# A change to a kernel

A Trainium2 kernel in raw Bass. Each change is traced through the code before it is run; then its result is given, and at the end why.

## The inputs

From the reference program:

~~~python
kernel_name = 'mk_gnn_preln_d2_gnn_r32_9a9099'
~~~

The reference program's inputs, by name, type and shape:

~~~text
x: float32 [50000, 128]
src: int32 [100000]
dst: int32 [100000]
edge_attr_64: float32 [1650000, 64]
L0_gnn_Wl1: float32 [128, 128]
L0_gnn_bl1: float32 [128]
L0_gnn_Wr1: float32 [128, 128]
L0_gnn_Wlh: float32 [2, 128, 128]
L0_gnn_blh: float32 [2, 128]
L0_gnn_Wrh: float32 [2, 128, 128]
L1_gnn_W: float32 [128, 128]
L1_gnn_att_src: float32 [128]
L1_gnn_att_dst: float32 [128]
L1_gnn_bias: float32 [128]
L1_gnn_We: float32 [64, 128]
L1_gnn_be: float32 [128]
~~~

## The kernel

This version passes the check below. Parts that the changes do not touch are left out, as marked.

~~~python
import concourse.bass as bass
from concourse import mybir
from contextlib import ExitStack
F32 = mybir.dt.float32
BF16 = mybir.dt.bfloat16
I32 = mybir.dt.int32
ALU = mybir.AluOpType
ACT = mybir.ActivationFunctionType
AX = mybir.AxisListType
P = 128
N = 50000
E = 100000
D = 128
TILE = 2 * P
NG = -(-N // TILE)
NPAD = NG * TILE
TAIL = N - (NG - 1) * TILE
BEYOND = 1 << 20
NW = 3
SG = 4
NSG = NG // SG
SW = 2 * SG + 1
NWIN = NSG * SW
CH = 5
RUN = CH * P
BAND = [0, 0, 1, 1, 1]
HALF = NG // 2
UNROLL = 12
WRING = UNROLL // SG * SW
MRING = SW
RING = 4
DEEP = 12
GRING = UNROLL // SG
NRING = 6
NT = -(-N // P)
NE = -(-E // P)
TAIL_T = N - (NT - 1) * P
NAT_P, NAT = 125, 800
CW = 132
FAR = float(1 << 18)
NOWHERE = -1000.0
BIG = 2.0 ** 126
CUT = 2.0 ** 100
LAYERS = 3
EP = (E // (RUN + 1) + 2) * (RUN + 1)
class Step:
# ... lines 47 to 56 left out
        self.there = i is not None or 0 <= off < NG
# ... lines 58 to 63 left out
    def at(self, d):
        return Step(self.i, self.off + d)
    def uses(self, ring):
        return self.off // ring if self.i is None else (UNROLL // ring) * self.i + self.off // ring
def steps(eng, late, body):
    for t in range(NG + late):
        body(Step(None, t))
def ahead(s, d):
    return [s.at(k) for k in range(d + 1)] if s.i is None and s.t == 0 else [s.at(d)]
def in_phase(q):
    return NG // DEEP + (q < NG % DEEP)
def gathered(q):
    return NW if q % SG == 0 else NW - 1
def columns(n):
    return (P, P + P) if n == 0 else (0, P) if n == SW - 1 else (0, TILE)
def wait(eng, sem, value):
    if not isinstance(value, int) or value > 0:
        eng.wait_ge(sem, value)
class Count:
    def __init__(self, sem):
        self.sem, self.base, self.per, self.i, self.n = sem, 0, 0, 0, 0
    def begin(self, per, i):
        self.per, self.i, self.n = per, i, 0
    def inc(self, instruction, by=1):
        instruction.then_inc(self.sem, by)
        self.n += by
    def now(self):
        return self.at(self.n)
    def at(self, n):
        return self.i * self.per + (self.base + n)
    def end(self, steps):
        assert self.n == self.per, (self.n, self.per)
        self.base += self.per * steps
def build(nc, x, src, dst, wl1, bl1, wr1, wlh, blh, wrh, w_gat, att_s, att_d, bias, out):
    ctx = ExitStack()
    with ctx:
        def sb(name, shape, dt=F32):
            return ctx.enter_context(nc.sbuf_tensor(name, shape, dt))
        def sem(name):
            return ctx.enter_context(nc.semaphore(name))
        tab = [nc.dram_tensor(f"tab{i}", [2 * NPAD, D], F32).ap() for i in range(2)]
        gen_h = nc.dram_tensor("gen_h", [NT * P, CW], F32).ap()
        gen_s = nc.dram_tensor("gen_s", [NT * P, CW], F32).ap()
        edges = [nc.dram_tensor(f"edges{i}", [EP], I32).ap() for i in range(2)]
        tab_c = nc.dram_tensor("tab_c", [NPAD, CW], F32).ap()
        x1_d = nc.dram_tensor("x1_d", [NPAD, D], F32).ap()
# ... lines 110 to 142 left out
        w_valid = [cmp_m[0:HALF, 0:RUN], cmp_n[0:HALF, 0:RUN]]
        w_int = sb("w_int", [HALF, 2, RUN], I32)
        qty = sb("qty", [HALF, 4, RUN])
        extra = sb("extra", [HALF, 1])
# ... lines 147 to 149 left out
        zero4 = sb("zero4", [HALF, 4])
        odd_i = sb("odd_i", [HALF, 1], I32)
        even = sb("even", [HALF, 1])
        carry = sb("carry", [HALF, 1])
        shift_m = sb("shift_m", [HALF, HALF])
        off_h = sb("off_h", [HALF, 2, 2])
        step_h = sb("step_h", [HALF, 2])
        stat = sb("stat", [P, 8])
        stat_sb = sb("stat_sb", [1, 8])
        flag_f = sb("flag_f", [1, 8])
        flag = sb("flag", [1, 1], I32)
        place = sb("place", [P, NG, CH])
        vals = sb("vals", [P, NG, CH, 4], BF16)
        cmask = sb("cmask", [P, 2, CH, TILE], BF16)
        placed = sb("placed", [P, NWIN, 4])
        idx = sb("idx", [P, NWIN], I32)
        dcol = sb("dcol", [P, NWIN])
        empty = sb("empty", [P, NWIN])
        ibuf = sb("ibuf", [P, GRING, SW], I32)
        rows = sb("rows", [P, WRING, CW])
        sage = sb("sage", [P, 26 * D * 2])
        own = sage[:, 0:2048].rearrange("p (r j d) -> p r j d", r=RING, j=2)
        xin = sb("xin", [P, RING, 2, D])
        mask = sb("mask", [P, MRING, TILE])
        gu = sage[:, 2048:4096].rearrange("p (r j d) -> p r j d", r=RING, j=2)
        h = sage[:, 4096:4608].rearrange("p (b d) -> p b d", b=2)
        h_t = sage[:, 4608:5120].rearrange("p (b d) -> p b d", b=2)
        act = sage[:, 5120:5376].rearrange("p (j d) -> p j d", j=2)
        zed = sage[:, 5376:5632].rearrange("p (j d) -> p j d", j=2)
        x1 = sage[:, 5632:6144].rearrange("p (b j d) -> p b j d", b=2, j=2)
        x1b = sage[:, 6144:6656].rearrange("p (b j d) -> p b j d", b=2, j=2)
        early = gu[0:HALF, :, :, :].rearrange("p r j d -> p (r j d)")
        w_hi = early[:, 0:RUN]
        w_d = early[:, RUN:3 * RUN].rearrange("p (q e) -> p q e", q=2)
        cnt = sb("cnt", [P, 2])
        inv = sb("inv", [P, NG, 2])
        bst = sb("bst", [P, 2, 6])
# ... lines 187 to 189 left out
        nmr = sb("nmr", [P, 2, 2])
        own_c = sb("own_c", [P, DEEP, 2, CW])
        cut = sb("cut", [P, WRING, TILE], BF16)
        prob = sage[:, 0:2304].rearrange("p (w n) -> p w n", w=SW)
        node_of = sage[:, 2304:3840].bitcast(BF16).rearrange("p (r e) -> p r e", r=NRING)
        x1c = sage[:, 3840:5376].rearrange("p (r j d) -> p r j d", r=NRING, j=2)
# ... lines 196 to 226 left out
        g1 = sb("g1", [P, 8])
        w_idx = sb("w_idx", [P, 1], I32)
        g_x = sb("g_x", [P, D])
        g_x1 = sb("g_x1", [P, D])
        g_x1b = sb("g_x1b", [P, D])
        g_h = sb("g_h", [P, D])
        g_t = sb("g_t", [P, 2 * P])
        g_st = sb("g_st", [P, 6])
        g_mv = sb("g_mv", [P, 2])
        g_out = sb("g_out", [P, D])
        bank = [ctx.enter_context(nc.psum_tensor(f"bank{i}", [P, 512], F32)) for i in range(8)]
        ps_agg = [bank[0], bank[1]]
        ps_t = [bank[2], bank[3]]
        ps_g = [bank[4], bank[5]]
        ps_u = [bank[6], bank[7]]
        ps_place = [bank[0], bank[1], bank[0]]
        ps_z = [bank[0], bank[1]]
        ps_e = bank[2]
        ps_o = bank[4:8]
        def pair(bk, w=D, stride=D):
            return bk[:, 0:2 * stride].rearrange("p (j w) -> p j w", j=2)[:, :, 0:w]
        names = ("const_g const_v prep_v prep_p prep_ld nat_ld nxt_ld wt_ld row_ld run_ld "
                 "wt_ps wt_cp first_ps idx_g cm_done pl_ps pl_cp prep_end "
                 "x_ld0 x_ld1 x_ld2 x_ld3 own_ld0 own_ld1 own_ld2 own_ld3 ibuf_cp mask_done agg_done cnt_v inv_v "
                 "z_v h_v ln_v ln_a rs_v nmr_v h_a tr_done ht_cp dense_done g_cp u_cp st0 st1 st2 "
                 "st3 x1_v x1b_v stx0 stx1 "
                 "one_v turn cl0 cl1 cl2 cl3 cl4 cl5 cl6 cl7 cl8 cl9 cl10 cl11 cx0 cx1 cx2 cx3 cx4 cx5 cut_v sc_a zm_done "
                 "mx_v mt_a ad_a fs_v pf_a br_done hs_v pr_a t1_v "
                 "pv_done res_v cd_v bn_v out0 out1 zrow flag_v flag_ps wg_cp flag_rdy "
                 "ge_ld0 ge_rows0 ge_st0 ge_ld1 ge_rows1 ge_st1 ge_ld2 ge_rows2 ge_st2 ge_ld3 ge_rows3 ge_st3 "
                 "gn_ld0 gn_st0 gn_ld1 gn_st1 gn_ld2 gn_st2 gn_ld3 gn_st3 gn_ld4 gn_st4 ge_v ge_a ge_m gn_v gn_a "
                 "gn_m low_g edge_st prep_seq turn_v turn_s chain_v chain_ps shift_g").split()
        S = {n: sem(n) for n in names}
        row_ld = [sem(f"row_ld{q}") for q in range(DEEP)]
        def rows_there(eng, g, ph):
            eng.wait_ge(row_ld[g.q], 16 * gathered(g.q) * ((ph - 1) * in_phase(g.q) + g.uses(DEEP) + 1))
        block = ctx.enter_context(nc.Block())
        def tab_rows(t, p):
            return tab[p][bass.ds(t * (2 * TILE), 2 * TILE), :].rearrange("(j p r) d -> p j (r d)", j=2, r=2)
        def node_rows(a, t):
            return a[bass.ds(t * TILE, TILE), :].rearrange("(j p) d -> p j d", j=2)
        def sync_program(eng):
            wt = S["wt_ld"]
# ... lines 270 to 297 left out
        def fast_sync(eng):
            def load_x(s):
                ld = S[f"x_ld{s.r}"]
                if s.last:
                    eng.dma_start(xin[0:TAIL, s.r, 0, :], x[N - TAIL:N, :]).then_inc(ld, 16)
                else:
                    eng.dma_start(xin[:, s.r, :, :], node_rows(x, s.t)).then_inc(ld, 16)
            def store(o, ph):
                eng.wait_ge(S["g_cp"], ph * NG + o.t + 1)
                eng.wait_ge(S["u_cp"], ph * NG + o.t + 1)
                eng.dma_start(tab_rows(o.t, ph % 2), gu[:, o.r, :, :]).then_inc(S[f"st{o.r}"], 16)
            def phase0(s):
                for g in ahead(s, 2):
                    if g.there:
                        wait(eng, S["h_a"], g.t - RING + 1)
                        load_x(g)
                if s.at(-5).there:
                    store(s.at(-5), 0)
# ... lines 316 to 321 left out
                def load(g):
                    wait(eng, S["h_v"], ka + g.t - RING + 1)
                    eng.dma_start(own[:, g.r, :, :], tab_rows(g.t, (ph - 1) % 2)).then_inc(S[f"own_ld{g.r}"], 16)
                    if ph == LAYERS:
                        wait(eng, S["x1_v"], g.t - RING + 1)
                        load_x(g)
                def phase(s):
                    for g in ahead(s, 2):
                        if g.there:
                            load(g)
                    if ph < LAYERS and s.at(-3).there:
                        store(s.at(-3), ph)
                    if ph == LAYERS and s.at(-1).there:
                        o = s.at(-1)
                        eng.wait_ge(S["x1b_v"], o.t + 1)
                        eng.dma_start(node_rows(x1_d, o.t), x1b[:, o.b, :, :]).then_inc(S[f"stx{o.b}"], 16)
                    if ph == LAYERS and s.at(-5).there:
                        o = s.at(-5)
                        eng.wait_ge(S["g_cp"], ph * NG + o.t + 1)
                        eng.dma_start(node_rows(tab_c, o.t), gu[:, o.r, :, 0:CW]).then_inc(S[f"st{o.r}"], 16)
# ... lines 342 to 349 left out
            def phase_c(s):
                for g in ahead(s, 4):
                    if g.there:
                        wait(eng, S["res_v"], g.t - DEEP + 1)
                        eng.dma_start(own_c[:, g.q, :, :], node_rows(tab_c, g.t)).then_inc(S[f"cl{g.q}"], 16)
                g = s.at(-3)
                if g.there:
                    wait(eng, S["res_v"], g.t - NRING + 1)
                    eng.dma_start(x1c[:, g.n, :, :], node_rows(x1_d, g.t)).then_inc(S[f"cx{g.n}"], 16)
                o = s.at(-8)
                if o.there:
                    eng.wait_ge(S["res_v"], o.t + 1)
                    if o.last:
                        eng.dma_start(out[N - TAIL:N, :], res[0:TAIL, o.b, 0, :]).then_inc(S[f"out{o.b}"], 16)
                    else:
                        eng.dma_start(node_rows(out, o.t), res[:, o.b, :, :]).then_inc(S[f"out{o.b}"], 16)
# ... lines 366 to 368 left out
        def gpsimd_program(eng):
# ... lines 370 to 396 left out
            for q in range(2):
                eng.indirect_dma_start(out=row_d[:, q, :], out_offset=None,
                                       in_=dst.rearrange("(p a) -> p a", a=NAT),
                                       in_offset=bass.IndirectOffsetOnAxis(ap=row_i[:, q:q + 1], axis=0)
                                       ).then_inc(S["row_ld"], 16)
            eng.wait_ge(S["prep_v"], 2)
            eng.wait_ge(S["edge_st"], 64)
            view = [a.rearrange("(p a) -> p a", a=RUN + 1) for a in edges]
            for q in range(2):
                for a, to in zip(view, (run_s, run_d)):
                    eng.indirect_dma_start(out=to[:, q, :], out_offset=None, in_=a,
                                           in_offset=bass.IndirectOffsetOnAxis(ap=start_i[:, q:q + 1], axis=1)
                                           ).then_inc(S["run_ld"], 16)
            eng.wait_ge(S["flag_rdy"], 1)
            ok = eng.value_load(flag[0:1, 0:1], min_val=0, max_val=1)
            with eng.If(ok):
                fast_gpsimd(eng)
            with eng.Else():
                general_gpsimd(eng)
        def fast_gpsimd(eng):
            eng.wait_ge(S["zrow"], 2)
            for ph in range(1, LAYERS + 2):
                ka = (ph - 1) * NG
                for r in range(RING):
                    eng.wait_ge(S[f"st{r}"], 16 * (ph * NG // RING))
                table = tab[(ph - 1) % 2] if ph <= LAYERS else tab_c
                width = D if ph <= LAYERS else CW
                last = 2 * NPAD - 1 if ph <= LAYERS else NPAD - 1
                def gathers(s):
                    if not s.there:
                        return
                    eng.wait_ge(S["ibuf_cp"], (ph - 1) * NSG + s.uses(SG) + 1)
                    if ph <= LAYERS:
                        wait(eng, S["agg_done"], ka + s.t - DEEP + 2)
                    else:
                        wait(eng, S["pv_done"], s.t - DEEP + 2)
                    if s.i is not None:
                        eng.sem_inc(S["turn"], 1)
                    for w in s.new:
                        eng.indirect_dma_start(out=rows[:, s.win[w], 0:width], out_offset=None, in_=table,
                                               in_offset=bass.IndirectOffsetOnAxis(
                                                   ap=ibuf[:, s.g, 2 * s.k + w:2 * s.k + w + 1], axis=0),
                                               bounds_check=last, oob_is_err=False
                                               ).then_inc(row_ld[s.q], 16)
                if ph == LAYERS + 1:
                    eng.wait_ge(S["agg_done"], LAYERS * NG)
                steps(eng, 0, gathers)
        def scalar_program(eng):
            for n in range(7):
                eng.wait_ge(S["wt_ps"], n + 1)
                to = wcat[:, n // 2, (n % 2) * D:(n % 2 + 1) * D] if n < 6 else w_t[:, :]
                eng.activation(to, bank[n][:, 0:P], ACT.Copy).then_inc(S["wt_cp"], 1)
            eng.activation(wg[:, 0:D], w_raw[:, 6, :], ACT.Copy).then_inc(S["wt_cp"], 1)
            eng.wait_ge(S["wt_ps"], 8)
            eng.activation(wg[:, D:D + 2], bank[0][:, 0:2], ACT.Copy).then_inc(S["wg_cp"], 1)
            for q in range(2):
                for k in range(4):
                    n = 4 * q + k
                    eng.wait_ge(S["prep_p"], n + 1)
                    view = bank[n % 4 + 2][:, 0:CH * HALF].rearrange("p (c t) -> p t c", c=CH)
                    to = place[:, :, :].rearrange("p (t u) c -> p t u c", u=2)[:, :, q, :] if k == 0 else \
                        vals[:, :, :, k - 1].rearrange("p (t u) c -> p t u c", u=2)[:, :, q, :]
                    eng.activation(to, view, ACT.Copy).then_inc(S["pl_cp"], 1)
            eng.wait_ge(S["flag_rdy"], 1)
            ok = eng.value_load(flag[0:1, 0:1], min_val=0, max_val=1)
# ... lines 462 to 465 left out
        def fast_scalar(eng):
            def norm_scale(g, k):
                eng.wait_ge(S["ln_v"], k + 1)
                eng.activation(std[:, g.b, :], mv[:, g.b, :, 1], ACT.Sqrt, bias=eps[:, 0:1]).then_inc(S["ln_a"], 1)
            def norm(g, k, kb, tile, at):
                eng.wait_ge(S["nmr_v"], k + 1)
                wait(eng, S["tr_done"], kb + g.t - 1)
                for j in range(2):
                    a = eng.activation(h[:, g.b, j * D:(j + 1) * D], tile[:, at, j, :], ACT.Relu,
                                       bias=nmr[:, g.b, j:j + 1], scale=rstd[:, g.b, j:j + 1])
                a.then_inc(S["h_a"], 1)
            def ht_copy(g, kb):
                eng.wait_ge(S["tr_done"], kb + g.t + 1)
                wait(eng, S["dense_done"], kb + g.t - 1)
                eng.activation(h_t[:, g.b, :], ps_t[g.b][:, 0:2 * P], ACT.Copy).then_inc(S["ht_cp"], 1)
            def g_copy(g, kb, width=D):
                eng.wait_ge(S["dense_done"], kb + g.t + 1)
                wait(eng, S[f"st{g.r}"], 16 * (kb // RING + g.uses(RING)))
                eng.activation(gu[:, g.r, :, 0:width], pair(ps_g[g.b], width, TILE), ACT.Copy).then_inc(S["g_cp"], 1)
            def phase0(s):
                if s.at(-1).there:
                    norm_scale(s.at(-1), s.t - 1)
                if s.at(-2).there:
                    norm(s.at(-2), s.t - 2, 0, xin, s.at(-2).r)
                if s.at(-3).there:
                    ht_copy(s.at(-3), 0)
                if s.at(-4).there:
                    g_copy(s.at(-4), 0)
                o = s.at(-2)
                if o.there and o.k == SG - 1:
                    eng.wait_ge(S["pl_ps"], o.t + 1)
                    eng.activation(placed[:, bass.ds(o.w - 2 * o.k, SW), 0:3],
                                   ps_place[o.g][:, 0:SW * 4].rearrange("p (w v) -> p w v", v=4)[:, :, 0:3],
                                   ACT.Copy).then_inc(S["prep_end"], 1)
            steps(eng, 4, phase0)
            def idx_copy(g, ph):
                for n in range(SG):
                    f = g.at(n)
                    wait(eng, row_ld[f.q], 16 * gathered(f.q) * ((ph - 1) * in_phase(f.q) + f.uses(DEEP)))
                eng.activation(ibuf[:, g.g, :], idx[:, bass.ds(g.w, SW)], ACT.Copy,
                               scale=1.0 if ph <= LAYERS else 0.5).then_inc(S["ibuf_cp"], 1)
            eng.wait_ge(S["idx_g"], 1)
            for ph in range(1, LAYERS + 1):
                kb = ph * NG
                def phase(s):
                    if ph == LAYERS and s.at(-2).there:
                        norm(s.at(-2), NG + s.t - 2, kb, x1, s.b)
                    if ph == LAYERS and s.at(-3).there:
                        ht_copy(s.at(-3), kb)
                    o = s.at(-3 if ph < LAYERS else -5)
                    if o.there:
                        g_copy(o, kb, D if ph < LAYERS else D + 2)
                    for g in ahead(s, 8):
                        if g.there and g.k == 0:
                            idx_copy(g, ph)
                    if ph < LAYERS and s.at(-1).there:
                        ht_copy(s.at(-1), kb)
                    if ph == LAYERS and s.at(-1).there:
                        norm_scale(s.at(-1), NG + s.t - 1)
                steps(eng, 5 if ph == LAYERS else 3, phase)
            def phase_c(s):
                for g in ahead(s, 8):
                    if g.there and g.k == 0:
                        idx_copy(g, LAYERS + 1)
                if s.there:
                    eng.wait_ge(S["cut_v"], s.t + 1)
                    rows_there(eng, s, LAYERS + 1)
                    wait(eng, S["zm_done"], s.t - 2)
                    for w in s.new:
                        a, b = columns(2 * s.k + w)
                        m = eng.activation(score[:, 2 * s.k + w, a:b], cut[:, s.win[w], a:b], ACT.Identity,
                                           bias=rows[:, s.win[w], D:D + 1])
                    m.then_inc(S["sc_a"], 1)
                o = s.at(-1)
                if o.there:
                    eng.wait_ge(S["mx_v"], o.t + 1)
                    wait(eng, S["br_done"], o.uses(SG) - 1)
                    eng.activation(node_of[:, o.n, :], ps_z[o.b][:, :], ACT.Identity, scale=1.0 / CUT,
                                   bias=ones[:, 0:1]).then_inc(S["mt_a"], 1)
                    if s.k == 0:
                        eng.wait_ge(S["fs_v"], 10 * o.uses(SG) + 5)
                        eng.activation(pself[:, :], dself[:, :], ACT.Exp).then_inc(S["pf_a"], 1)
                o = s.at(-5)
                if o.there:
                    eng.wait_ge(S["hs_v"], 4 * o.uses(SG) + 4)
                    wait(eng, S["pv_done"], o.t - 2)
                    for w in o.new:
                        a, b = columns(2 * o.k + w)
                        m = eng.activation(prob[:, 2 * o.k + w, a:b], cut[:, o.win[w], a:b], ACT.Exp,
                                           bias=ed[:, o.g, 2 * o.k + w:2 * o.k + w + 1])
                    m.then_inc(S["pr_a"], 1)
# ... lines 557 to 589 left out
        def fast_tensor(eng):
            eng.wait_ge(S["pl_cp"], 8)
            def placing(s):
                eng.wait_ge(S["cm_done"], s.t + 1)
                if s.k == 0:
                    wait(eng, S["prep_end"], s.uses(SG) - (s.g > 0))
                to = ps_place[s.g]
                for w in range(NW):
# ... lines 598 to 606 left out
            def turn_h(g, kb, ready, n):
                eng.wait_ge(ready, n)
                wait(eng, S["ht_cp"], kb + g.t - 1)
                for j in range(2):
                    m = eng.transpose(ps_t[g.b][:, j * P:(j + 1) * P], h[:, g.b, j * D:(j + 1) * D], ident[:, :])
                m.then_inc(S["tr_done"], 1)
            def dense(g, kb, w_g, w_u, width):
                eng.wait_ge(S["ht_cp"], kb + g.t + 1)
                wait(eng, S["g_cp"], kb + g.t - 1)
                if w_u is not None:
                    wait(eng, S["u_cp"], kb + g.t - 1)
                for j in range(2):
                    m = eng.matmul(ps_g[g.b][:, j * TILE:j * TILE + width], h_t[:, g.b, j * P:(j + 1) * P], w_g,
                                   start=True, stop=True)
                    if w_u is not None:
                        m = eng.matmul(ps_u[g.b][:, j * TILE:j * TILE + D], h_t[:, g.b, j * P:(j + 1) * P], w_u,
                                       start=True, stop=True)
                m.then_inc(S["dense_done"], 1)
            def phase0(s):
                if s.at(-2).there:
                    turn_h(s.at(-2), 0, S["h_a"], s.t - 1)
                if s.at(-1).there:
                    placing(s.at(-1))
                if s.at(-3).there:
                    dense(s.at(-3), 0, wcat[:, 0, 0:D], wcat[:, 0, D:2 * D], D)
            steps(eng, 3, phase0)
            for ph in range(1, LAYERS + 1):
                kb = ph * NG
                ka = (ph - 1) * NG
                def phase(s):
                    if s.there:
                        eng.wait_ge(S["mask_done"], ka + s.t + 1)
                        wait(eng, S["z_v"], ka + s.t - 1)
                        rows_there(eng, s, ph)
                        for w, j, m0 in ((0, 0, 0), (1, 0, 1), (1, 1, 2), (2, 1, 3)):
                            c0 = P * (1 - m0 % 2)
                            eng.matmul(ps_agg[s.b][:, j * TILE:j * TILE + D + 1],
                                       mask[:, s.win[w] % MRING, c0:c0 + P], rows[:, s.win[w], 0:D + 1],
                                       start=(m0 % 2 == 0), stop=False)
                            if m0 == 1:
                                eng.wait_ge(S[f"own_ld{s.r}"], 16 * (ka // RING + s.uses(RING) + 1))
                            if m0 % 2:
                                m = eng.matmul(ps_agg[s.b][:, j * TILE:j * TILE + D], ident[:, :],
                                               own[:, s.r, j, 0:D], start=False, stop=True)
                        m.then_inc(S["agg_done"], 1)
                    if ph < LAYERS:
                        if s.at(-1).there:
                            turn_h(s.at(-1), kb, S["h_v"], ka + s.t)
                        if s.at(-2).there:
                            dense(s.at(-2), kb, wcat[:, ph, 0:D], wcat[:, ph, D:2 * D], D)
                    else:
                        if s.at(-3).there:
                            turn_h(s.at(-3), kb, S["h_a"], NG + s.t - 2)
                        if s.at(-4).there:
                            dense(s.at(-4), kb, wg[:, :], None, D + 2)
# ... lines 662 to 664 left out
            def phase_c(s):
                if s.there:
                    eng.wait_ge(S["sc_a"], s.t + 1)
                    wait(eng, S["mt_a"], s.t - 1)
                    for j in range(2):
                        for n in range(2):
                            m = eng.transpose(ps_z[s.b][:, j * TILE + n * P:j * TILE + (n + 1) * P],
                                              score[:, 2 * s.k + j + n, (1 - n) * P:(2 - n) * P], ident[:, :])
                    m.then_inc(S["zm_done"], 1)
                o = s.at(-6)
                if o.there:
                    eng.wait_ge(S["pr_a"], o.t + 1)
                    wait(eng, S["res_v"], o.t - SG + 1)
                    for j in range(2):
                        for n in range(2):
                            m = eng.matmul(ps_o[o.k][:, j * TILE:j * TILE + D + 3],
                                           prob[:, 2 * o.k + j + n, (1 - n) * P:(2 - n) * P],
                                           rows[:, o.win[j + n], 0:D + 3], start=(n == 0), stop=(n == 1))
                    m.then_inc(S["pv_done"], 1)
                o = s.at(-1)
                if o.there and s.k == 0:
                    eng.wait_ge(S["mt_a"], o.t + 1)
                    eng.wait_ge(S["fs_v"], 10 * o.uses(SG) + 10)
                    wait(eng, S["hs_v"], 4 * o.uses(SG))
                    for w in range(SW):
                        for h in (w - 1, w):
                            if 0 <= h < 2 * SG:
                                f = o.at(h // 2 - SG + 1)
                                at = (h % 2) * TILE + (w - h) * P
                                m = eng.matmul(ps_e[:, 6 * w:6 * w + 6], node_of[:, f.n, at:at + P],
                                               adm_b[:, h, :, :].rearrange("p v k -> p (v k)"),
                                               start=(h == max(w - 1, 0)), stop=(h == min(w, 2 * SG - 1)))
                    m.then_inc(S["br_done"], 1)
            steps(eng, 6, phase_c)
        def vector_program(eng):
# ... lines 700 to 706 left out
            def op(ins):
                seq[0] += 1
                ins.then_inc(S["prep_seq"], 1)
                eng.wait_ge(S["prep_seq"], seq[0])
# ... lines 711 to 740 left out
            eng.sem_inc(S["prep_v"], 1)
            eng.wait_ge(S["row_ld"], 32)
            for q in range(2):
                op(eng.tensor_scalar(cmp_n[0:HALF, :], row_d[:, q, :], thr[0:HALF, q:q + 1], None, ALU.is_lt))
# ... lines 745 to 823 left out
        def fast_vector(eng, op):
            eng.wait_ge(S["pl_cp"], 8)
            def place_mask(s):
                wait(eng, S["pl_ps"], s.t - 1)
                for c in range(CH):
                    m = eng.tensor_scalar(cmask[:, s.b, c, :], iota_c[:, BAND[c] * P:BAND[c] * P + TILE],
                                          place[:, bass.ds(s.t, 1), c:c + 1].rearrange("p t c -> p (t c)"),
                                          None, ALU.is_equal)
                m.then_inc(S["cm_done"], 1)
            def stats(g, k, tile, at):
                wait(eng, S["ln_v"], k)
                for j in range(2):
                    m = eng.bn_stats(bst[:, j, :], tile[:, at, j, :])
                m.then_inc(S["bn_v"], 1)
            def stats_end(g, k):
                eng.wait_ge(S["bn_v"], k + 1)
                if g.i is not None:
                    eng.sem_inc(S["turn_v"], 1)
                for j in range(2):
                    m = eng.bn_aggr(mv[:, g.b, j, :], bst[:, j, :])
                m.then_inc(S["ln_v"], 1)
            def scale(g, k):
                eng.wait_ge(S["ln_a"], k + 1)
                wait(eng, S["h_a"], k - 1)
                eng.reciprocal(rstd[:, g.b, :], std[:, g.b, :]).then_inc(S["rs_v"], 1)
            def shift(g, k):
                eng.wait_ge(S["rs_v"], k + 1)
                eng.scalar_tensor_tensor(nmr[:, g.b, :], mv[:, g.b, :, 0], -1.0, rstd[:, g.b, :], ALU.mult,
                                         ALU.mult).then_inc(S["nmr_v"], 1)
            def u_copy(g, kb, layer):
                eng.wait_ge(S["dense_done"], kb + g.t + 1)
                wait(eng, S[f"st{g.r}"], 16 * (kb // RING + g.uses(RING)))
                eng.tensor_tensor(gu[:, g.r, :, D:2 * D], pair(ps_u[g.b], D, TILE),
                                  b_bc[:, layer, :].unsqueeze(1).to_broadcast([P, 2, D]), ALU.add
                                  ).then_inc(S["u_cp"], 1)
            def phase0(s):
                if s.there:
                    eng.wait_ge(S[f"x_ld{s.r}"], 16 * (s.uses(RING) + 1))
                    stats(s, s.t, xin, s.r)
                if s.at(-1).there:
                    scale(s.at(-1), s.t - 1)
                if s.at(-4).there:
                    u_copy(s.at(-4), 0, 0)
                if s.at(-1).there:
                    shift(s.at(-1), s.t - 1)
                if s.there:
                    place_mask(s)
                    stats_end(s, s.t)
            steps(eng, 4, phase0)
            eng.wait_ge(S["prep_end"], NSG)
            pv = placed[:, :, :]
            idx_f = idx[:, :]
            dc_f = dcol[:, :]
            op(eng.tensor_scalar(dc_f, pv[:, :, 2], -1.0, None, ALU.add))
            op(eng.tensor_scalar(empty[:, :], dc_f, 0.0, FAR, ALU.is_lt, ALU.mult))
            op(eng.scalar_tensor_tensor(empty[:, :], pv[:, :, 1], 2.0, empty[:, :], ALU.mult, ALU.add))
            op(eng.scalar_tensor_tensor(idx_f, pv[:, :, 0], 512.0, empty[:, :], ALU.mult, ALU.add))
            eng.sem_inc(S["idx_g"], 1)
            def masks(g, to, io, done, w, value):
                if w not in g.new:
                    return
                a, b = columns(2 * g.k + w)
                node = dcol[:, bass.ds(g.w + w, 1)]
                if value is None:
                    m = eng.tensor_scalar(to[:, g.win[w] % MRING, a:b], io[:, a:b], node, None, ALU.is_equal)
                else:
                    m = eng.tensor_scalar(to[:, g.win[w], a:b], io[:, a:b], node, value, ALU.not_equal, ALU.mult)
                if w == NW - 1:
                    m.then_inc(S[done], 1)
            for ph in range(1, LAYERS + 1):
                ka = (ph - 1) * NG
                kb = ph * NG
                if ph == LAYERS:
                    for r in range(RING):
                        eng.wait_ge(S[f"st{r}"], 16 * (ph * NG // RING))
                    eng.memset(gu[:, :, :, D + 2:CW], 1.0).then_inc(S["one_v"], 1)
                def phase(s):
                    def mask_part(w):
                        g = s.at(1)
                        if g.there:
                            if w == 0:
                                wait(eng, S["agg_done"], ka + g.t - 1)
                            masks(g, mask, iota, "mask_done", w, None)
                    if s.i is None and s.t == 0:
                        for w in range(NW):
# ... lines 909 to 912 left out
                    if s.there:
                        eng.wait_ge(S["agg_done"], k + 1)
                        acc_ps = pair(ps_agg[s.b], D + 1, TILE)
                        if ph == 1:
                            eng.tensor_scalar(cnt[:, :], acc_ps[:, :, D], 1.0, None, ALU.add).then_inc(S["cnt_v"], 1)
                    if s.there:
                        mask_part(0)
                        inv_t = inv[:, bass.ds(s.t, 1), :].rearrange("p t j -> p (t j)")
                        if ph == 1:
                            eng.wait_ge(S["cnt_v"], k + 1)
                            eng.reciprocal(inv_t, cnt[:, :]).then_inc(S["inv_v"], 1)
                        mask_part(1)
                        mask_part(2)
                        if ph == 1:
                            eng.wait_ge(S["inv_v"], k + 1)
                        wait(eng, S["h_v"], k)
                        for j in range(2):
# ... lines 930 to 946 left out
                    if ph == LAYERS:
                        if s.there:
                            eng.wait_ge(S["h_v"], k + 1)
                            eng.wait_ge(S[f"x_ld{s.r}"], 16 * (NG // RING + s.uses(RING) + 1))
                            wait(eng, S["h_a"], NG + s.t - 1)
                            eng.tensor_tensor(x1[:, s.b, :, :], act[:, :, :], xin[:, s.r, :, :], ALU.add
                                              ).then_inc(S["x1_v"], 1)
                        o = s.at(-1)
                        if o.there:
                            scale(o, NG + o.t)
                            wait(eng, S[f"stx{o.b}"], 16 * o.uses(2))
                            eng.tensor_tensor(x1b[:, o.b, :, :], x1[:, o.b, :, :],
                                              b_bc[:, LAYERS, :].unsqueeze(1).to_broadcast([P, 2, D]), ALU.add
# ... lines 960 to 962 left out
            def phase_c(s):
                def cut_part(g, w):
                    if g.there:
                        if w == 0:
                            wait(eng, S["pr_a"], g.t - DEEP + 2)
                        masks(g, cut, iota_b, "cut_v", w, -CUT)
                if s.i is None and s.t == 0:
# ... lines 970 to 974 left out
                if front:
                    for n in range(SG):
                        f = s.at(n - SG)
                        eng.wait_ge(S[f"cl{f.q}"], 16 * (f.uses(DEEP) + 1))
                    q0 = s.at(-SG).q
                    oc = own_c[:, q0:q0 + SG, :, :].rearrange("p r j c -> p (r j) c")
                    base = 10 * o.uses(SG)
                    fs = S["fs_v"]
                    wait(eng, S["br_done"], o.uses(SG))
                    eng.wait_ge(S["mx_v"], o.t + 1)
                    eng.tensor_tensor(top[:, :], mx[:, :], oc[:, :, D], ALU.max).then_inc(fs, 1)
                    wait(eng, S["pf_a"], o.uses(SG))
                    eng.tensor_tensor(zs[:, 1, :], oc[:, :, D], oc[:, :, D + 1], ALU.add)
                    eng.tensor_copy(adm[:, :, 0], oc[:, :, D + 1])
# ... lines 989 to 1006 left out
                if r.there:
                    eng.wait_ge(S["pv_done"], r.t + 1)
                    if r.k == 0:
                        eng.wait_ge(S["fs_v"], 10 * r.uses(SG) + 10)
                    eng.scalar_tensor_tensor(dsum[:, :], pair(ps_r, D + 3, TILE)[:, :, D + 2], 1e-16,
                                             pself_2[:, r.g, 2 * r.k:2 * r.k + 2], ALU.add, ALU.add
# ... lines 1013 to 1029 left out
                if front:
                    eng.wait_ge(fs, base + 8)
                    eng.tensor_tensor(adm_b[:, :, :, 2], adm_r[:, :, :], adm_b[:, :, :, 1], ALU.subtract
                                      ).then_inc(fs, 1)
                    eng.wait_ge(S["pf_a"], o.uses(SG) + 1)
                    eng.tensor_scalar(pself_2[:, o.g, :], pself[:, :], 2.0, None, ALU.mult).then_inc(fs, 1)
                b = s.at(-2)
# ... lines 1037 to 1039 left out
                if back:
                    at = 4 * b.uses(SG)
                    w0 = b.win[0] - 2 * b.k
                    eng.wait_ge(S["br_done"], b.uses(SG) + 1)
                    eng.tensor_reduce(edge_v[:, :, :].rearrange("p w v -> p (w v)"),
                                      pse.rearrange("p (a k) -> p a k", k=3), AX.X, ALU.add).then_inc(hs, 1)
# ... lines 1046 to 1049 left out
                if back:
                    eng.wait_ge(hs, at + 1)
                    eng.tensor_tensor(ez[:, :], rows[:, w0:w0 + SW, D], edge_v[:, :, 0], ALU.add).then_inc(hs, 1)
                if r.there:
                    eng.wait_ge(S["cd_v"], 2 * r.t + 2)
                    eng.wait_ge(S["t1_v"], r.t + 1)
                    eng.wait_ge(S[f"cx{r.n}"], 16 * (r.uses(NRING) + 1))
                    wait(eng, S[f"out{r.b}"], 16 * r.uses(2))
                    m = eng.scalar_tensor_tensor(res[:, r.b, 0, :], part_o[:, 0, :], rden[:, 0:1],
                                                 x1c[:, r.n, 0, :], ALU.mult, ALU.add)
# ... lines 1060 to 1066 left out
                if back:
                    eng.wait_ge(hs, at + 3)
                    wait(eng, S["pr_a"], b.t - DEEP + 1)
                    eng.tensor_tensor(ed[:, b.g, :], el[:, :], edge_v[:, :, 1], ALU.subtract).then_inc(hs, 1)
            steps(eng, 7, phase_c)
        NODE_V, NODE_M, NODE_A = (4, 5, 5, 12, 12), (0, 2, 2, 4, 0), (2, 1, 1, 4, 1)
        def tile_of(a, t, w=None):
            rows_ = a[bass.ds(t * P, P), :] if not isinstance(t, int) else a[t * P:(t + 1) * P, :]
            return rows_ if w is None else rows_[:, 0:w]
        def node_loop(eng, body):
            with eng.Fori(0, NT - 1) as t:
                body(t, P)
            body(NT - 1, TAIL_T)
# ... lines 1080 to 1117 left out
        def general_gpsimd(eng):
            stored = {0: 32, 1: 32, 2: 32, 3: 48}
            v_base = 0
            for ph in range(LAYERS + 1):
                ld, rw, st = Count(S[f"ge_ld{ph}"]), Count(S[f"ge_rows{ph}"]), Count(S[f"ge_st{ph}"])
                eng.wait_ge(S[f"gn_st{ph}"], stored[ph] * NT)
                table = gen_h if ph < LAYERS else tab_c[0:NT * P, :]
                k = 3 if ph == LAYERS else 2
                v_n = 7 + 1 if ph < LAYERS else 18
                with eng.Fori(0, NE) as i:
                    ld.begin(32, i)
                    rw.begin(16 * k, i)
                    st.begin(16, i)
                    for c in range(2):
                        ld.inc(eng.dma_start(se[:, c:c + 1],
                                             edges[c][bass.ds(i * P, P)].rearrange("(p a) -> p a", a=1)), 16)
                    eng.wait_ge(S[f"ge_ld{ph}"], ld.now())
                    eng.sem_inc(S["turn"], 1)
                    for to, frm, c in ((g_row, table, 0), (g_sum, gen_s, 1), (g_dst, table, 1))[:k]:
                        rw.inc(eng.indirect_dma_start(out=to[:, :], out_offset=None, in_=frm,
                                                      in_offset=bass.IndirectOffsetOnAxis(ap=se[:, c:c + 1], axis=0),
                                                      bounds_check=N - 1, oob_is_err=False), 16)
                    eng.wait_ge(S["ge_v"], i * v_n + (v_base + v_n))
                    eng.sem_inc(S["turn"], 1)
                    st.inc(eng.indirect_dma_start(out=gen_s,
                                                   out_offset=bass.IndirectOffsetOnAxis(ap=w_idx[:, :], axis=0),
                                                  in_=g_new[:, :], in_offset=None,
                                                  bounds_check=N - 1, oob_is_err=False), 16)
                    eng.wait_ge(S[f"ge_st{ph}"], st.now())
                    eng.sem_inc(S["turn"], 1)
                for c in (ld, rw, st):
                    c.end(NE)
                v_base += v_n * NE
        def general_scalar(eng):
            v_base = m_base = 0
            for ph in range(LAYERS + 2):
                vn = NODE_V[ph]
                mn = NODE_M[ph]
                if ph == LAYERS + 1:
                    with eng.Fori(0, NE) as i:
# ... lines 1158 to 1161 left out
                        eng.wait_ge(S["ge_m"], i * 4 + (2 * NE * LAYERS + 3))
                        eng.activation(wide[:, :], bank[2][:, 0:P], ACT.Copy).then_inc(S["ge_a"], 1)
                def body(t, n):
                    def a(ins):
                        ins.then_inc(S["gn_a"], 1)
                    def v_at(n):
                        eng.wait_ge(S["gn_v"], t * vn + (v_base + n))
                    def m_at(n):
                        eng.wait_ge(S["gn_m"], t * mn + (m_base + n))
# ... lines 1171 to 1240 left out
            def edge_ids(o, i, kb):
                eng.wait_ge(S[f"ge_ld{kb // NE}"], i * 32 + 32)
                o(eng.tensor_copy(df[:, :], se[:, 1:2]))
                o(eng.tensor_scalar(wide[:, :], ones[:, :], df[:, 0:1], None, ALU.mult))
            def first_of(o):
                o(eng.tensor_tensor(tmp[:, :], same[:, :], low[:, :], ALU.mult))
                o(eng.tensor_reduce(g1[:, 0:1], tmp[:, :], AX.X, ALU.max))
                o(eng.tensor_scalar(g1[:, 1:2], g1[:, 0:1], FAR, None, ALU.mult))
                o(eng.tensor_tensor(w_idx[:, :], g1[:, 1:2], df[:, :], ALU.add))
# ... lines 1250 to 1253 left out
                    def o(ins):
                        ev.inc(ins)
                        eng.wait_ge(S["ge_v"], ev.now())
# ... lines 1257 to 1268 left out
                    def o(ins):
                        ev.inc(ins)
                        eng.wait_ge(S["ge_v"], ev.now())
# ... lines 1272 to 1304 left out
                    def o(ins):
                        nv.inc(ins)
                        eng.wait_ge(S["gn_v"], nv.now())
                    def stats_of(tile):
                        o(eng.bn_stats(g_st[:, :], tile))
                        if n == P:
                            eng.sem_inc(S["turn_v"], 1)
                        o(eng.bn_aggr(g_mv[:, :], g_st[:, :]))
                    def scale_of(a_at):
                        eng.wait_ge(S["gn_a"], t * an + (a_base + a_at))
                        o(eng.reciprocal(g1[:, 1:2], g1[:, 0:1]))
                        o(eng.scalar_tensor_tensor(g1[:, 2:3], g_mv[:, 0:1], -1.0, g1[:, 1:2], ALU.mult, ALU.mult))
# ... lines 1317 to 1359 left out
_INS = ['x', 'src', 'dst', 'L0_gnn_Wl1', 'L0_gnn_bl1', 'L0_gnn_Wr1', 'L0_gnn_Wlh', 'L0_gnn_blh', 'L0_gnn_Wrh',
        'L1_gnn_W', 'L1_gnn_att_src', 'L1_gnn_att_dst', 'L1_gnn_bias']
def kernel(**inputs):
# ... lines 1363 to 1368 left out
    for name in _INS:
        a = _np.ascontiguousarray(inputs[name])
        arrays[f"in_{name}"] = a
        args.append(nc.dram_tensor(f"in_{name}", a.shape, _mybir.dt.from_np(a.dtype), kind="ExternalInput").ap())
    args.append(nc.dram_tensor("out_0", (N, D), _mybir.dt.float32, kind="ExternalOutput").ap())
# ... lines 1374 to 1376 left out
~~~

## The check

Each version is built for the chip and then run in the instruction-level simulator with its race detector on. The run must end, and the outputs must be finite and agree with the reference within bounds. A version can fail by a data race, a semaphore race, a deadlock, NaN or inf, wrong values, a read of memory that it has not written, or a refusal by the build. The simulator fills memory that was never written with NaN and refuses most reads of bytes that still belong to an earlier tile.

## Change 1, to the kernel above

~~~diff
--- before.py
+++ after.py
@@ -165,7 +165,8 @@
         idx = sb("idx", [P, NWIN], I32)
         dcol = sb("dcol", [P, NWIN])
         empty = sb("empty", [P, NWIN])
-        ibuf = sb("ibuf", [P, GRING, SW], I32)
+        empty_c = place[:, :, :].rearrange("p t c -> p (t c)")[:, 0:NWIN]
+        idx_c = sb("idx_c", [P, NWIN], I32)
         rows = sb("rows", [P, WRING, CW])
         sage = sb("sage", [P, 26 * D * 2])
         own = sage[:, 0:2048].rearrange("p (r j d) -> p r j d", r=RING, j=2)
@@ -247,7 +248,7 @@
             return bk[:, 0:2 * stride].rearrange("p (j w) -> p j w", j=2)[:, :, 0:w]
         names = ("const_g const_v prep_v prep_p prep_ld nat_ld nxt_ld wt_ld row_ld run_ld "
                  "wt_ps wt_cp first_ps idx_g cm_done pl_ps pl_cp prep_end "
-                 "x_ld0 x_ld1 x_ld2 x_ld3 own_ld0 own_ld1 own_ld2 own_ld3 ibuf_cp mask_done agg_done cnt_v inv_v "
+                 "x_ld0 x_ld1 x_ld2 x_ld3 own_ld0 own_ld1 own_ld2 own_ld3  mask_done agg_done cnt_v inv_v "
                  "z_v h_v ln_v ln_a rs_v nmr_v h_a tr_done ht_cp dense_done g_cp u_cp st0 st1 st2 "
                  "st3 x1_v x1b_v stx0 stx1 "
                  "one_v turn cl0 cl1 cl2 cl3 cl4 cl5 cl6 cl7 cl8 cl9 cl10 cl11 cx0 cx1 cx2 cx3 cx4 cx5 cut_v sc_a zm_done "
@@ -420,12 +421,12 @@
                 for r in range(RING):
                     eng.wait_ge(S[f"st{r}"], 16 * (ph * NG // RING))
                 table = tab[(ph - 1) % 2] if ph <= LAYERS else tab_c
+                source = idx if ph <= LAYERS else idx_c
                 width = D if ph <= LAYERS else CW
                 last = 2 * NPAD - 1 if ph <= LAYERS else NPAD - 1
                 def gathers(s):
                     if not s.there:
                         return
-                    eng.wait_ge(S["ibuf_cp"], (ph - 1) * NSG + s.uses(SG) + 1)
                     if ph <= LAYERS:
                         wait(eng, S["agg_done"], ka + s.t - DEEP + 2)
                     else:
@@ -435,7 +436,7 @@
                     for w in s.new:
                         eng.indirect_dma_start(out=rows[:, s.win[w], 0:width], out_offset=None, in_=table,
                                                in_offset=bass.IndirectOffsetOnAxis(
-                                                   ap=ibuf[:, s.g, 2 * s.k + w:2 * s.k + w + 1], axis=0),
+                                                   ap=source[:, s.w + w:s.w + w + 1], axis=0),
                                                bounds_check=last, oob_is_err=False
                                                ).then_inc(row_ld[s.q], 16)
                 if ph == LAYERS + 1:
@@ -498,13 +499,6 @@
                                    ps_place[o.g][:, 0:SW * 4].rearrange("p (w v) -> p w v", v=4)[:, :, 0:3],
                                    ACT.Copy).then_inc(S["prep_end"], 1)
             steps(eng, 4, phase0)
-            def idx_copy(g, ph):
-                for n in range(SG):
-                    f = g.at(n)
-                    wait(eng, row_ld[f.q], 16 * gathered(f.q) * ((ph - 1) * in_phase(f.q) + f.uses(DEEP)))
-                eng.activation(ibuf[:, g.g, :], idx[:, bass.ds(g.w, SW)], ACT.Copy,
-                               scale=1.0 if ph <= LAYERS else 0.5).then_inc(S["ibuf_cp"], 1)
-            eng.wait_ge(S["idx_g"], 1)
             for ph in range(1, LAYERS + 1):
                 kb = ph * NG
                 def phase(s):
@@ -515,18 +509,12 @@
                     o = s.at(-3 if ph < LAYERS else -5)
                     if o.there:
                         g_copy(o, kb, D if ph < LAYERS else D + 2)
-                    for g in ahead(s, 8):
-                        if g.there and g.k == 0:
-                            idx_copy(g, ph)
                     if ph < LAYERS and s.at(-1).there:
                         ht_copy(s.at(-1), kb)
                     if ph == LAYERS and s.at(-1).there:
                         norm_scale(s.at(-1), NG + s.t - 1)
                 steps(eng, 5 if ph == LAYERS else 3, phase)
             def phase_c(s):
-                for g in ahead(s, 8):
-                    if g.there and g.k == 0:
-                        idx_copy(g, LAYERS + 1)
                 if s.there:
                     eng.wait_ge(S["cut_v"], s.t + 1)
                     rows_there(eng, s, LAYERS + 1)
@@ -874,11 +862,14 @@
             pv = placed[:, :, :]
             idx_f = idx[:, :]
             dc_f = dcol[:, :]
+            place_c = empty_c[:, :]
             op(eng.tensor_scalar(dc_f, pv[:, :, 2], -1.0, None, ALU.add))
             op(eng.tensor_scalar(empty[:, :], dc_f, 0.0, FAR, ALU.is_lt, ALU.mult))
+            op(eng.tensor_tensor(place_c, pv[:, :, 1], empty[:, :], ALU.add))
+            op(eng.scalar_tensor_tensor(idx_c[:, :], pv[:, :, 0], 256.0, place_c, ALU.mult, ALU.add))
             op(eng.scalar_tensor_tensor(empty[:, :], pv[:, :, 1], 2.0, empty[:, :], ALU.mult, ALU.add))
-            op(eng.scalar_tensor_tensor(idx_f, pv[:, :, 0], 512.0, empty[:, :], ALU.mult, ALU.add))
-            eng.sem_inc(S["idx_g"], 1)
+            eng.scalar_tensor_tensor(idx_f, pv[:, :, 0], 512.0, empty[:, :], ALU.mult, ALU.add
+                                     ).then_inc(S["idx_g"], 1)
             def masks(g, to, io, done, w, value):
                 if w not in g.new:
                     return
~~~

### Trace

1. The hunks in order.
 - Buffers: `ibuf` [P, GRING, SW] is removed. `empty_c` is a view of the first NWIN floats of `place`. `idx_c` is a new [P, NWIN] I32 tensor.
 - Names: `ibuf_cp` leaves the semaphore list.
 - `fast_gpsimd`: `source = idx if ph <= LAYERS else idx_c` is added, and `eng.wait_ge(S["ibuf_cp"], ...)` is removed.
 - `gathers`: the index operand becomes `source[:, s.w + w:s.w + w + 1]`.
 - `fast_scalar`: `idx_copy`, its waits on `row_ld`, its two call sites and `eng.wait_ge(S["idx_g"], 1)` are removed.
 - `fast_vector`: two ops are added that write `place_c` and `idx_c`. The last op drops its `op(...)` wrapper and attaches `.then_inc(S["idx_g"], 1)`.

2. Sizes. NG = ceil(50000/256) = 196, NSG = 49, SW = 9, NWIN = 441, CH = 5. `place` holds 196*5 = 980 floats per partition, so a 441-float view fits. `idx_c` adds 1764 bytes per partition and `ibuf` gives back 3*9*4 = 108. Growth is 1656 bytes. Allocations are partly left out, so no total can be formed.

3. Does the new index name the same window? The old path copied `idx[:, bass.ds(g.w, SW)]` at a step with `g.k == 0`, then read column `2 * s.k + w` of that group. `o.w - 2 * o.k` in `phase0` shows that `w` of a step is the group's base plus 2k. So `s.w + w` is base + 2k + w, the same column. First trip, t = 0: windows 0, 1, 2. Middle trip, t = 98 (group 24, k = 2): base 216, windows 220 to 222, less any not in `s.new`. Last trip, t = 195 (group 48, k = 3): base 432, 432 + 6 + 2 = 440, inside 441. The slices stay in bounds.

4. Do the values for the attention phase agree? Old: 0.5 * (512*pv0 + 2*pv1 + empty), which is 256*pv0 + pv1, plus FAR/2 = 131072 for an empty slot. New: `place_c = pv1 + empty`, then `256.0 * pv0 + place_c`, so an empty slot carries FAR = 262144. The bound for that phase is NPAD - 1 = 196*256 - 1 = 50175. Both empty forms lie beyond it and are skipped by `oob_is_err=False`. Live entries are equal, and all are exact in fp32 since they stay below 2^24.

5. Is `empty` read before it is overwritten? `place_c` reads it after `op(... is_lt, ALU.mult)` has completed on `prep_seq`, and the later overwrite comes after `place_c` has completed in the same way. `idx_c` is written through `op` too. These VectorE read-after-writes are each held by a semaphore wait, which is one of the cures that the Trainium skill's VectorE page gives for them.

6. Is overwriting `place` safe? Its writers are the ScalarE copies counted by `pl_cp`, and `fast_vector` begins with `eng.wait_ge(S["pl_cp"], 8)`. Its printed reader in the fast path is `place_mask` on VectorE. Before the new ops VectorE waits `prep_end` = NSG. Each of those increments follows `pl_ps`, and `placing` waits `cm_done` at s.t + 1, so all 196 mask instructions have completed. This view is free by then.

7. The operands: `tensor_tensor` with two fp32 SBUF inputs on all 128 partitions, and `scalar_tensor_tensor` with an int32 SBUF output, as the existing `idx_f` line has. Both inputs start at partition 0, so the quadrant hazard does not arise.

8. Now the removed waits. Formerly the order into a gather was: VectorE finishes `idx` through `op`, then `sem_inc(S["idx_g"], 1)`; ScalarE waits `idx_g` >= 1, copies to `ibuf`, increments `ibuf_cp`; GpSimd waits `ibuf_cp`. Both links are gone. VectorE still increments `idx_g`, now on the instruction that writes `idx`. Which instruction waits on it? No printed line does after the change: the only printed wait, in `fast_scalar`, is deleted, and no hunk adds one to `fast_gpsimd`, whose body is printed whole.

9. Does another wait on GpSimd imply that `idx` is written? For ph = 1 the sequence is `zrow` >= 2, then `st0` to `st3` >= 16*49 = 784, then `gathers` at t = 0. There `wait(eng, S["agg_done"], 0 + 0 - 12 + 2)` has value -10 and emits nothing. The gather then issues, reading `idx[:, 0:1]`.
 The `st` counts come from `store(o, 0)` on the sync queue, which waits `g_cp` and `u_cp`. The last `u_cp`, for tile 195, is made by VectorE in `phase0` at step 199, before `wait_ge(S["prep_end"], NSG)` and before any of the six index ops. `g_cp` comes from ScalarE after `dense_done`, likewise a phase 0 matter. So the 784 can be reached with `idx` unwritten.

10. `zrow` is incremented in lines left out. Its printed wait is the one preceding the loop, and the printed index block makes no increment of it. No printed line ties it to the index ops.

11. How far does the gap reach? For t = 0 to 10 the `agg_done` value is at most 0, so those eleven steps gather unordered. At t = 11 the value is 1: TensorE's first aggregation waits `mask_done`, which VectorE produces after issuing the `idx` write. From there an indirect order exists, though too late for the first eleven. Semaphores on a GpSimd queue give order only where a wait is placed; DMA descriptor generation reads the offsets when it runs, not when VectorE is ready.

12. Could timing hide it? After the last `u_cp` VectorE still has six 441-element ops, each closed by a semaphore round trip apart from the last. The remaining DMA store takes about 2 µs by the skill's DMA page. The two run side by side with nothing between them, so the write of `idx` and the gather's read can overlap or invert. A race detector needs no particular timing for this: write by VectorE and read by the GpSimd gather lack any path.

13. `idx_c` in phase 4: GpSimd waits `agg_done` >= 588 before those gathers, and aggregation waited masks made after `idx_c` completed. That read is ordered.

14. Removing the `row_ld` waits on ScalarE served only reuse of `ibuf` slots. `idx` and `idx_c` are not rewritten later, so nothing else is lost there. The deletion of `ibuf` has no leftover printed reader.

15. Weighing: indices, values, aliasing and operands hold. The unordered read of `idx` by the first eleven gather steps of phase 1 is present on every schedule. Garbage offsets or unwritten bytes would be its consequences, met only if the gather runs early. The forecast is a data race on `idx` between VectorE's last index op and the GpSimd gathers.

Verdict before the run: it fails with a data race (chance of passing: 6 in 100).

### Result

The version failed with a data race.

~~~text
RaceCondition: Single-core race (core 0)
READ(idx) without proper synchronization with prior op WRITE(idx) which is DVE instruction #2485, but this READ is only synchronized with DVE instructions through #2479.
Prior Instruction I-46171 : DVE TensorScalarPtr wait:S[prep_seq]>=126 out=[dt.int32@idx_set:[[441, 128], [1, 441]]] in=[dt.float32@placed_set:[[1764, 128], [4, 441]], 512, dt.float32@empty_set:[[441, 128], [1, 441]]] op0=AluOpType.mult reverse0=False op1=AluOpType.add reverse1=False apply_transpose=False is_tensor_scalar_addr=False is_scalar_tensor_tensor=True is_tensor_tensor_scan=False negate_second_output=False  update:S[idx_g]++1
Current Instruction I-6029 :  PL DMACopy out=[dt.float32@rows_set:[[3564, 128], [1, 128]]] in=[dt.float32@tab0_set:[[128, 100352], [1, 128]], dt.int32@idx_set:[[441, 128], [1, 1]], R[Pool_val_100351_6027]] queue=qPoolDynamic mode=Copy oob_is_err=False cce_op=AluOpType.bypass single_packet=False ant_dge_precooked=False  update:S[row_ld0]+=16
~~~

## Trying a fix

Steps 8, 9 and 11 found it: DVE #2485, I-46171, writes `idx` and increments `idx_g`; Pool gather I-6029 reads it, synchronized only through #2479. `fast_gpsimd` must wait for `idx_g` once, before all gathers. No other printed reader of `idx` or `idx_c` escapes that wait.

~~~diff
--- before.py
+++ after.py
@@ -416,4 +416,5 @@
                 general_gpsimd(eng)
         def fast_gpsimd(eng):
+            eng.wait_ge(S["idx_g"], 1)
             eng.wait_ge(S["zrow"], 2)
             for ph in range(1, LAYERS + 2):
~~~

The increment sits on the instruction that writes `idx`, so count 1 means that write is complete. `idx_c` completed earlier through `prep_seq`, so it is covered too. VectorE reaches the increment after phase 0 without needing a gather, so no cycle of waits appears. The wait adds no buffer. The remaining risk is an order that the deleted ScalarE waits gave to left-out lines; the printed `rows_there` waits make that unlikely. Chance of passing: 90 in 100.

The patched version passed the check.

The run confirms that the wait closes the reported race and that no second fault shows in the check; the patched version was not run on a chip. The patch cures the fault. It holds GpSimd once, until `idx` is written, which the first gather needs anyway, and keeps the whole change, `ibuf` and `idx_copy` still removed. The printed code shows no other place to mend.

## Why change 1 failed

The deciding rule, from the Trainium skill's architecture page, is that engines run independently and are ordered only by semaphores. Before the change the order passed through ScalarE: it waited for `idx_g`, copied to `ibuf` and raised `ibuf_cp`, for which GpSimd waited. A chip has the same hazard: an early gather takes wrong row numbers. How often that happens was not run.

The trace in hindsight. The forecast was right. Steps 8 and 9 decided it: no printed waiter on `idx_g` remains, and `st` = 784 can be reached with `idx` unwritten.

Step 6 is false in "all 196 mask instructions": `place_mask` issues CH = 5 per step, so 980, with 196 increments of `cm_done`. Its conclusion stands, though the `pl_ps` increment it uses lies in left-out lines of `placing`.

Step 10 rested on left-out lines for `zrow`. The result settles that doubt: no wait on GpSimd's path ordered the gather after the `idx` write.

No second fault was named, and the patched version, with one wait added, showed none.

To carry over. When a change removes a staging copy and lets a gather read the source buffer directly, check that the gathering engine still waits, directly or through a chain of other engines' waits, for the source's final write, and compute its remaining waits for the first trips, where a ring wait can be zero or negative and emit nothing.
